# A change to a kernel

A Trainium2 kernel in raw Bass. Each change is traced through the code before it is run; then its result is given, and at the end why.

## The inputs

The reference program's inputs, by name, type and shape:

~~~text
x: float32 [100000, 32]
src: int32 [25000]
dst: int32 [25000]
edge_attr_10: float32 [25000, 10]
edge_attr_3: float32 [25000, 3]
edge_weight: float32 [25000]
L0_gnn_W1: float32 [10, 16]
L0_gnn_W2: float32 [16, 896]
L1_gnn_Wq: float32 [4, 32, 32]
L1_gnn_Wk: float32 [4, 32, 32]
L1_gnn_Wv: float32 [4, 32, 32]
L1_gnn_Wout: float32 [32, 32]
~~~

## The kernel

This version passes the check below. Parts that the changes do not touch are left out, as marked.

~~~python
import numpy as np
import concourse.bass as bass
from concourse import mybir
from contextlib import ExitStack
F32 = mybir.dt.float32
I32 = mybir.dt.int32
BF16 = mybir.dt.bfloat16
F16 = mybir.dt.float16
ALU = mybir.AluOpType
ACT = mybir.ActivationFunctionType
AX = mybir.AxisListType.X
P = 128
FEAT = 32
# ... lines 14 to 23 left out
def build_gnn(nc, x, src, dst, attr10, attr3, weight, W1, W2, Wq, Wk, Wv, Wout, out):
    N = x.shape[0]
    E = src.shape[0]
    GA = 7
    T = -(-E // P)
    T = -(-T // (4 * GA)) * (4 * GA)
    TAIL = E - (P - 1) * T
    NG = T // GA
# ... lines 32 to 39 left out
    KU = SLOTS * VU
    TACT = 3
# ... lines 42 to 44 left out
    DP = 124
    RPP = N // DP
    DR = -(-RPP // NG)
    ND = NG
    DLAST = RPP - (ND - 1) * DR
    DREM = N - DP * RPP
    assert 0 < TAIL <= T and NG % 2 == 0 and GA % 2 == 1 and NCH % 2 == 1 and T % GA == 0 and 0 < DLAST < DR and DREM <= DP and HEADS == 4
    assert N <= 4 * 25600 and UNITS * GA == CH * NCH
    HALF = T // 2
    CT = 14
    NCHUNK = T // CT
    PAIRS = CT // 2
    HALVES = (range(0, PAIRS // 2), range(PAIRS // 2, PAIRS))
    assert NCHUNK * CT == T and CT % 2 == 0 and HALF <= P and 2 * T <= 512
    NONE_ROW = P * T
# ... lines 60 to 68 stand in the diff
    LEAD1 = 4
    AHEAD = 23
    LEAD2 = 8
    NPS = NCHUNK - C1
    NB = 4
    BW = NB * GA
    NBLK = NG // NB
    assert NBLK * NB == NG
    assert ND == 2 * NP and 1 < NPS < NP - 1
    ctx = ExitStack()
    with ctx:
        def sb(name, shape, dt=F32):
            return ctx.enter_context(nc.sbuf_tensor(name, shape, dt))
        def pb(name, cols=512):
            return ctx.enter_context(nc.psum_tensor(name, [P, cols], F32))
        def sem(name):
            return ctx.enter_context(nc.semaphore(name))
        def part(area, at, *dims, parts=P):
            n = int(np.prod(dims))
            v = area[0:parts, at:at + n]
            names = "abcd"[:len(dims)]
            return v.rearrange(f"p ({' '.join(names)}) -> p {' '.join(names)}", **dict(zip(names, dims))) \
                if len(dims) > 1 else v
# ... lines 92 to 102 left out
        is_last = sb("is_last", [P, T])
        holds = sb("holds", [P, T])
# ... lines 105 to 113 left out
        run = sb("run", [P, T, FEAT])
        agg = sb("agg_or_stacks", [P, T * FEAT])
        h1d_area = sb("h1d_or_products", [P, T * FEAT])
        run_flat = run[:, :, :].rearrange("p t f -> p (t f)")
        aggr = part(agg, 0, T, FEAT)
        h1d = part(h1d_area, 0, T, FEAT)
        at = 0
        stack = part(agg, at, SLOTS * NR * ROW // 2).bitcast(BF16).rearrange("p (n s c) -> p n s c", s=SLOTS, c=VU)
        at += SLOTS * NR * ROW // 2
        stackT = [part(agg, at, UNITS * GA * P // 2, parts=KU).bitcast(BF16).rearrange("c (u e) -> c u e", e=P),
# ... lines 124 to 135 left out
        assert at <= T * FEAT
        hflat = hrow.rearrange("p t u c -> p (t u) c")
        assert ROW * 2 == UNITS * VU
        prod = part(h1d_area, 0, 2 * GA, HID, OG)
        at = 2 * GA * HID * OG
# ... lines 141 to 144 left out
        assert at <= T * FEAT
# ... lines 146 to 160 left out
        at = HEADS * T
# ... lines 162 to 169 left out
        assert at <= 4 * HEADS * T
        at = 0
# ... lines 172 to 181 left out
        assert at <= T * FEAT
        yflagT = sameT
        late = sb("halves_or_steps", [P, CT * P // 2 + 4 * T])
        first_half = part(late, 0, 2 * TACT, HID // 2, OG)
        vb = sb("src_everywhere", [P, CT * P])
        steps = part(late, 0, CT * P // 2).bitcast(F16)
# ... lines 188 to 191 left out
        bias_q = sb("bias_of_src", [P, T])
        greater = sb("counts_greater", [P, T])
        found_i = sb("found_i", [P, CT], I32)
        found_f = sb("found_f", [P, 2, CT])
        xin = sb("xin", [P, 2, DR, FEAT])
        dcen = sb("dcen", [P, DR, FEAT])
        dsqr = sb("dsqr", [P, DR, FEAT])
        dstat = sb("dstat", [P, 4, DR])
        ident = sb("ident", [P, P])
        identb = sb("identb", [P, P], BF16)
        eps = sb("eps", [P, 1])
        wscale = sb("wscale", [P, 1])
        w1bd = sb("w1bd", [GA * EMB, GA * HID])
        w_s = sb("w2_scalar_stacks", [KU, 2, HID, OG], BF16)
        w_v = sb("w2_vector_stack", [KU, HID, MOUT], BF16)
# ... lines 207 to 213 stand in the diff
        carry = sb("carry", [P, 2, FEAT])
        flagT = sb("flagT", [FEAT, 3, P])
        keepT = sb("keepT", [FEAT, 2, P])
        farT = sb("farT", [FEAT, 4, P])
        endT = sb("endT", [FEAT, 2, P])
        carryT = sb("carryT", [FEAT, 2, P])
        first_far = stat_d[:, 0, :]
        last_far = stat_d[:, 1, :]
        at = 0
        dst_i = part(run_flat, at, T).bitcast(I32)
        at += T
        dprev_i = part(run_flat, at, T).bitcast(I32)
        at += T
        dstep = part(run_flat, at, T)
        at += T
# ... lines 229 to 236 left out
        src_turned = part(run_flat, at, 2, P, parts=HALF)
# ... lines 238 to 246 left out
        wqkvT = part(run_flat, at, 3, P, parts=FEAT)
        at += 3 * P
        wout = part(run_flat, at, FEAT, parts=FEAT)
        at += FEAT
        gu = part(run_flat, at, 2, P, parts=FEAT)
        at += 2 * P
        assert at <= T * FEAT
        at = 0
        w2s = part(h1d_area, at, HID, OG, parts=SC)
        at += HID * OG
        w2d = part(h1d_area, at, HID, MOUT, parts=VU)
        at += HID * MOUT
        w2e = part(h1d_area, at, HID, MOUT, parts=VU)
        at += HID * MOUT
        w2v = part(h1d_area, at, HID, MOUT, parts=VU)
        at += HID * MOUT
        w2s_rest = part(h1d_area, at, HID, OG, parts=SC)
        at += HID * OG
        w2v_rest = part(h1d_area, at, HID, MOUT, parts=VU)
        at += HID * MOUT
        w2s_part = part(h1d_area, at, 3 * HID * OG // 2, parts=SC).bitcast(BF16).rearrange(
            "p (a j o) -> p a j o", a=3, o=OG)
        at += 3 * HID * OG // 2
        w2v_part = part(h1d_area, at, 3 * HID * MOUT // 2, parts=VU).bitcast(BF16).rearrange(
            "p (a j o) -> p a j o", a=3, o=MOUT)
        at += 3 * HID * MOUT // 2
        zero_row = part(h1d_area, at, FEAT)
        at += FEAT
        assert at <= 2 * GA * HID * OG
        small = pb("small")
        turn = [pb("turnA"), pb("turnB")]
        tens = [pb("tens0", 1024), pb("tens1", 1024)]
# ... lines 279 to 284 stand in the diff
        at += T
        first_run_p = part(sums, at, T)
        at += T
        assert at <= 512
        ysum = part(small, 0, GA, FEAT)
        ytmp = part(small, GA * FEAT, FEAT, GA)
        assert 2 * GA * FEAT <= 512
        s_pad = sem("edge_list_pads_set")
        s_padf = sem("feature_pads_set")
        s_dst = sem("dst_loaded")
        s_src = sem("src_loaded")
        s_prev = sem("dst_before_loaded")
        s_borders = sem("borders_loaded")
        s_feat = sem("edge_features_loaded")
        s_wz = sem("weight_buffers_zeroed")
# ... lines 300 to 351 left out
        s_embS = sem("emb_on_sbuf")
        s_hps = sem("hidden_product_ready")
        s_hid = sem("hidden_ready")
        s_xl = [sem("dense_rows_loaded0"), sem("dense_rows_loaded1")]
# ... lines 356 to 385 left out
        s_q = sem("query_ready")
# ... lines 387 to 409 left out
        def cols(ap, g, n=GA):
            return ap[:, g * n:(g + 1) * n]
        def past(g, n):
            return g > n
        def fits(g):
            return g < NG
        def spread(ap, axis, dims):
            full = [slice(None)] * (len(ap.shape) + 1)
            full[axis] = None
            return ap[tuple(full)].to_broadcast(dims)
# ... lines 420 to 427 left out
        def _(sp):
# ... lines 429 to 445 left out
            for place, which in enumerate((0, 0, 1, 1, 2, 0)):
# ... lines 447 to 450 left out
            xrows = x[0:DP * RPP, :].rearrange("(p r) f -> p (r f)", p=DP)
            orows = out[0:DP * RPP, :].rearrange("(p r) f -> p (r f)", p=DP)
            def rows_of(d):
                return DLAST if d == ND - 1 else DR
            def slice_of(rows, d, n):
                return rows[:, d * (DR * FEAT):(d * DR + n) * FEAT]
            def load(d):
                n = rows_of(d)
                if d > 1:
                    sp.wait_ge(s_dout[d % 2], d // 2 * 16)
                sp.dma_start(xin[0:DP, d % 2, 0:n, :].rearrange("p r f -> p (r f)"), slice_of(xrows, d, n)
                             ).then_inc(s_xl[d % 2], 16)
                if n == DLAST:
                    sp.dma_start(xin[0:DREM, d % 2, DLAST, :], x[DP * RPP:N, :]).then_inc(s_xl[d % 2], 16)
            def store(d):
                n = rows_of(d)
                sp.wait_ge(s_ddone, d + 1)
                sp.dma_start(slice_of(orows, d, n), xin[0:DP, d % 2, 0:n, :].rearrange("p r f -> p (r f)")
                             ).then_inc(s_dout[d % 2], 16)
                if n == DLAST:
                    sp.dma_start(out[DP * RPP:N, :], xin[0:DREM, d % 2, DLAST, :]).then_inc(s_dout[d % 2], 16)
            def store_runs(i):
                a, b = MARKS[i] * GA, MARKS[i + 1] * GA
                sp.wait_ge(s_runc, MARKS[i + 1])
                sp.dma_start(rs_rows[:, a:b], run[:, a:b]).then_inc(s_rs, 16)
            load(0)
            load(1)
# ... lines 478 to 483 left out
            src_flat = src_cols.rearrange("(o t) e -> o (t e)", o=1)
            def spread_src(c):
                rows = src_flat[:, c * (CT * P):(c + 1) * (CT * P)]
                sp.dma_start(vb[:, :], rows.to_broadcast([P, CT * P])).then_inc(s_vb, 16)
            spread_src(0)
            for g, d in SLICE1.items():
                store(d)
                load(d + 2)
                if g in MARKS[1:]:
                    store_runs(MARKS.index(g) - 1)
            store_runs(len(MARKS) - 2)
            for c in range(1, C1 + 1):
                sp.wait_ge(s_S, c)
                spread_src(c)
# ... lines 498 to 503 stand in the diff
                    spread_src(g // 2 + (C1 + 1))
                if g in SLICE2:
                    store(SLICE2[g])
                if g - 2 in SLICE2 and SLICE2[g - 2] + 2 < ND:
                    load(SLICE2[g - 2] + 2)
            sp.wait_ge(s_dout[0], 16 * (ND // 2))
            sp.wait_ge(s_dout[1], 16 * (ND // 2 + 1))
        @block.gpsimd
        def _(pool):
            nc.gpsimd.memset(ident[:], 0.0).then_inc(s_id0, 1)
            nc.gpsimd.iota(row_base[:], [[0, 1]], base=0, channel_multiplier=T).then_inc(s_base, 1)
            nc.gpsimd.iota(no_row_i[:], [[0, 1]], base=NONE_ROW, channel_multiplier=1).then_inc(s_base, 1)
            pool.wait_ge(s_id0, 1)
            nc.gpsimd.affine_select(out=ident[:], in_=ident[:], compare_op=ALU.not_equal, fill=1.0, base=0,
                                    pattern=[[-1, P]], channel_multiplier=1).then_inc(s_id, 1)
            pool.wait_ge(s_id, 1)
            nc.gpsimd.tensor_copy(identb[:], ident[:]).then_inc(s_id, 1)
            def paced(t):
                if t == 10:
                    pool.wait_ge(s_gsb, 1)
# ... lines 524 to 539 left out
            for t in range(T):
# ... lines 541 to 544 left out
                for side, idx in enumerate((idx_s, idx_d)):
# ... lines 546 to 558 left out
            for t in range(T):
                c, i = t // CT, t % CT
# ... lines 561 to 567 left out
                nc.gpsimd.indirect_dma_start(
                    aggr[:, t, :], None, rs, bass.IndirectOffsetOnAxis(ap=ridx[:, t:t + 1], axis=0)
                ).then_inc(s_rsg[g % LEAD2], 16)
            pool.wait_ge(s_dout[0], 16 * (ND // 2))
            pool.wait_ge(s_dout[1], 16 * (ND // 2 + 1))
            for t in range(T):
                if t % GA == 0:
                    pool.wait_ge(s_orow, t // GA + 1)
                nc.gpsimd.indirect_dma_start(
                    out, bass.IndirectOffsetOnAxis(ap=sidx[:, t:t + 1], axis=0), aggr[:, t, :], None,
# ... lines 578 to 586 left out
        def _(act):
            act.wait_ge(s_wz, 1)
            loads = []
            def load(dest, source):
                act.dma_start(dest, source).then_inc(s_wl, 16)
                loads.append(1)
            w2_rows = W2.rearrange("j (i u w) -> i u j w", i=7, w=MOUT)
            WA_S, WB_S, WA_G, WB_G, WC, WD, WE = range(7)
            load(w2d, w2_rows[WD])
            load(w2e, w2_rows[WE])
            for rows, plan in ((slice(0, VU), (WA_S, WA_G, WC)), (slice(VU, SC), (WB_S, WB_G, WE))):
                for col, which in enumerate(plan):
                    load(w2s[rows, :, col * MOUT:(col + 1) * MOUT], w2_rows[which])
            for t in range(GA):
                load(w1bd[t * EMB:(t + 1) * EMB, t * HID:(t + 1) * HID], W1)
            for a, w in enumerate((Wq, Wk, Wv)):
                load(wqk[:, a, :], w.rearrange("h f o -> (h f) o"))
            load(wout, Wout)
            assert len(loads) == N_LOADS
# ... lines 606 to 628 left out
            def dense_square(d):
                act.wait_ge(s_dcen, d + 1)
                nc.scalar.activation(dsqr[0:DP], dcen[0:DP], ACT.Square).then_inc(s_dsq, 1)
            def dense_deviation(d):
                act.wait_ge(s_dvar, d + 1)
                nc.scalar.activation(dstat[0:DP, 2, :], dstat[0:DP, 1, :], ACT.Sqrt, bias=eps[0:DP, 0:1],
                                     scale=1.0 / FEAT).then_inc(s_dstd, 1)
            def stage_emb(n):
                nc.scalar.copy(embB[:], cols(emb, n)).then_inc(s_embB, 1)
            def take_emb(n):
                act.wait_ge(s_embT, n + 1)
                nc.scalar.copy(embT[:], small[0:GA * EMB, 0:P]).then_inc(s_embS, 1)
            def hidden(n, b):
# ... lines 642 to 644 left out
                nc.scalar.activation(hid[:, b].rearrange("p t j -> p (t j)"), small[:, P:P + GA * HID], ACT.Relu,
                                     scale=2.0 ** 0.5 / (4 * EMB ** 0.5)).then_inc(s_hid, 1)
            def first_parts(n):
                act.wait_ge(s_h, n + 1)
                nc.scalar.copy(stack[:, :, 0:SLOTS:2, :], spread(hflat, 2, [P, UNITS * GA, 3, VU])).then_inc(s_hi, 1)
            def second_parts(n):
                act.wait_ge(s_r1, n + 1)
                nc.scalar.copy(stack[:, :, 1:4:2, :], spread(rest, 2, [P, UNITS * GA, 2, VU])).then_inc(s_mid, 1)
# ... lines 653 to 657 left out
            def multiply(g, b):
# ... lines 659 to 661 left out
                bank = tens[(b + TACT) % 2][:, :].rearrange("p (a c) -> p a c", a=2)
                for j in range(HID):
                    last = nc.scalar.activation(prod[:, 2 * TACT:2 * TACT + 2, j, :], bank[:, :, j * OG:(j + 1) * OG],
                                                ACT.Copy, scale=hid[:, b, TACT, j:j + 1])
                last.then_inc(s_tact, 1)
            def flags(g, b):
                if past(g, 1):
                    act.wait_ge(s_run, g - 1)
                nc.scalar.copy(sameT[:, b, :, 1:], cols(same, g)[:, None, :].to_broadcast([P, FEAT, GA])
                               ).then_inc(s_same, 1)
            def gates(g):
                act.wait_ge(s_vmix, g + 1)
                nc.scalar.activation(gate[:, 0], outs[:, :, 0:VU], ACT.Tanh).then_inc(s_tanh, 1)
            def keep_run(g, b):
                act.wait_ge(s_run, g + 1)
                nc.scalar.copy(cols(run, g), runT[:, b, :, 1:].rearrange("p f t -> p t f")).then_inc(s_runc, 1)
            act.wait_ge(s_flags, 1)
            stage_emb(0)
            square(0)
            deviation(0)
            first_parts(0)
            second_parts(0)
            take_emb(0)
# ... lines 685 to 693 stand in the diff
                if next1:
                    first_parts(g + 1)
                    take_emb(g + 1)
                if past(g, 0):
                    gates(g - 1)
                if next1:
                    second_parts(g + 1)
                if next2:
                    stage_emb(g + 2)
                multiply(g, b)
                if next2:
                    square(g + 2)
                if g in SLICE1:
                    dense_square(SLICE1[g])
# ... lines 708 to 712 left out
                if g in SLICE1:
                    dense_deviation(SLICE1[g])
# ... lines 715 to 730 left out
                group(k, 1)
            group(NP - 1, 0)
            group(NP - 1, 1)
            gates(NG - 1)
            keep_run(NG - 1, 1)
            def compare(c, pairs):
                of = cols(bias_q, c, CT)
                to = cols(greater, c, CT)
                for i in pairs:
                    act.wait_ge(s_diff, c * PAIRS + (i + 1))
                    bank = (sums, turn[1])[i % 2]
                    for j in range(2):
                        t = 2 * i + j
                        last = nc.scalar.activation(below[:, t % 4], bank[:, j * T:(j + 1) * T], ACT.Sigmoid,
                                                    bias=of[:, t:t + 1], scale=256.0, accum_out=to[:, t:t + 1])
# ... lines 746 to 751 stand in the diff
                nc.scalar.activation(cols(h1d, j, BW), cols(h1d, j, BW), ACT.Relu).then_inc(s_dq, 1)
            dst_square(0)
            dst_square(1)
            def src_square(g, b):
                act.wait_ge(s_bc, g + 1)
                if past(g, 1):
                    act.wait_ge(s_bv, g - 1)
                nc.scalar.activation(q1s[:, b], c1s[:, b], ACT.Square)
                nc.scalar.activation(cols(aggr, g), c1s[:, b], ACT.Relu).then_inc(s_bq, 1)
            def stage_rows(g):
                nc.scalar.copy(rows_blk.rearrange("p (t f) -> p t f", f=FEAT), cols(h1d, g)).then_inc(s_hdB, 1)
            def take_turned(g, b):
                act.wait_ge(s_hdT, g + 1)
                if past(g, 1):
                    act.wait_ge(s_q, g - 1)
                nc.scalar.copy(rowsT[:, b, 0, :], turn[0][:, 0:P])
                nc.scalar.copy(rowsT[0:3 * FEAT, b, 1, :], turn[0][0:3 * FEAT, P:2 * P]).then_inc(s_hdS, 1)
            def group2(k, b, found):
                g = k * 2 + b
                if g % NB == 0 and g // NB + 2 < NBLK:
                    dst_square(g // NB + 2)
                if g in SLICE2:
                    dense_square(SLICE2[g])
                if g in SLICE2:
                    dense_deviation(SLICE2[g])
                if g == NG - 7:
# ... lines 778 to 785 left out
            def dst_deviation():
                act.wait_ge(s_dv, NBLK)
                nc.scalar.activation(stat_d[:, 2, :], stat_d[:, 2, :], ACT.Sqrt, bias=eps[:, 0:1],
# ... lines 789 to 804 left out
            act.wait_ge(s_bv, NG)
            nc.scalar.activation(stat_d[:, 3, :], stat_d[:, 3, :], ACT.Sqrt, bias=eps[:, 0:1],
# ... lines 807 to 809 left out
            def take_weighted(g, b):
# ... lines 811 to 813 left out
                nc.scalar.copy(zT[:, b, 0:4, :].rearrange("c t e -> c (t e)"), tens[b][:, 0:4 * P])
                nc.scalar.copy(zT[:, b, 4:GA, :].rearrange("c t e -> c (t e)"), tens[b][:, 4 * P:GA * P]
                               ).then_inc(s_zS, 1)
            def output_flags(g, b):
                act.wait_ge(s_yfree, g + 1)
                nc.scalar.copy(yflagT[:, b, :, 1:], cols(same, g)[:, None, :].to_broadcast([P, FEAT, GA])
# ... lines 820 to 829 left out
        def _(pe):
# ... lines 831 to 836 left out
            for a in range(3):
                mm = nc.tensor.transpose(small[0:FEAT, a * P:(a + 1) * P], crossing[:, a, :], ident[:])
# ... lines 839 to 855 left out
            def turn_emb(n):
# ... lines 857 to 859 left out
                nc.tensor.transpose(small[0:GA * EMB, 0:P], embB[:].rearrange("p t c -> p (t c)"), ident[:]
                                    ).then_inc(s_embT, 1)
            def hidden_product(n):
# ... lines 863 to 865 left out
                nc.tensor.matmul(small[:, P:P + GA * HID], embT[:], w1bd[:], start=True, stop=True).then_inc(s_hps, 1)
            def turn_units(n, b, chunks):
                pe.wait_ge(s_lo, n + 1)
                for c in chunks:
                    if past(n, 0) or c > 1:
                        pe.wait_ge(s_turned, n * NCH + (c - 1))
                    bank = turn[(b + c) % 2][0:KU, :].bitcast(BF16)
                    for i in range(CH):
                        mm = nc.tensor.transpose(bank[:, i * P:(i + 1) * P],
                                                 stack[:, c * CH + i].rearrange("p s c -> p (s c)"), identb[:])
                    mm.then_inc(s_turn, 1)
            def product(g, b, t):
# ... lines 878 to 884 left out
                bank = tens[(b + t) % 2]
                for i, u in enumerate((0, UNITS - 1)):
                    nc.tensor.matmul(bank[:, 0:HID * OG], stackT[b][:, UNITS * t + u, :],
                                     w_s[:, i].rearrange("c j o -> c (j o)"), start=(i == 0), stop=(i == 1))
                vec = bank[:, 512:512 + HID * OG].rearrange("p (j o) -> p j o", o=OG)
# ... lines 890 to 939 left out
            sum_first(NG - 1)
            sum_rest(NG - 1)
            def search(c, pairs):
                pe.wait_ge(s_S, c + 1)
                for i in pairs:
# ... lines 945 to 948 left out
                    bank = (sums, turn[1])[i % 2]
                    for j in range(2):
# ... lines 951 to 953 left out
                        nc.tensor.matmul(bank[:, j * T:(j + 1) * T], of, dhi[:], start=True, stop=False)
                        mm = nc.tensor.matmul(bank[:, j * T:(j + 1) * T], of, dlo[:], start=False, stop=True)
                    mm.then_inc(s_diff, 1)
            def cross(n, done):
                pe.wait_ge(s_ends, done + 1)
                if done == 0:
                    pe.wait_ge(s_firsts, 16)
                nc.tensor.transpose(small[0:n, 0:P], ends[:, 0, 0:n], ident[:])
                nc.tensor.transpose(small[0:n, P:2 * P], ends[:, 1, 0:n], ident[:]).then_inc(s_endT, 1)
                pe.wait_ge(s_carT, done + 1)
                nc.tensor.transpose(small[:, 2 * P:2 * P + n], carryT[0:n, 0, :], ident[0:n, 0:n])
                nc.tensor.transpose(small[:, 2 * P + FEAT:2 * P + FEAT + n], carryT[0:n, 1, :],
                                    ident[0:n, 0:n]).then_inc(s_car, 1)
            pe.wait_ge(s_tanh, NG)
            pe.wait_ge(s_vmix, NG)
# ... lines 969 to 978 left out
            def query(g, b):
# ... lines 980 to 982 left out
                nc.tensor.matmul(tens[b][:, 0:4 * P], rowsT[:, b, 0, :],
                                 gbd[:, :, :].rearrange("p t e -> p (t e)"), start=True, stop=True)
                nc.tensor.matmul(tens[b][:, 4 * P:GA * P], rowsT[0:3 * FEAT, b, 1, :],
                                 gbd[0:3 * FEAT, 0:3, :].rearrange("p t e -> p (t e)"),
                                 start=True, stop=True).then_inc(s_q, 1)
# ... lines 988 to 1008 left out
            def turn_weighted(g, b):
# ... lines 1010 to 1012 left out
                else:
                    pe.wait_ge(s_qfree, NG)
                for t in range(GA):
                    mm = nc.tensor.transpose(tens[b][:, t * P:(t + 1) * P], zbuf[:, b, t, :], ident[:])
# ... lines 1017 to 1040 left out
        def _(dve):
# ... lines 1042 to 1061 left out
            v.memset(dstat[:], 1.0)
# ... lines 1063 to 1077 left out
            v.tensor_reduce(length2, v3, AX, ALU.add).then_inc(s_vsq, 1)
# ... lines 1079 to 1084 left out
            v.tensor_copy(holds[:, 0:T - 1], same[:, 1:T])
            v.memset(holds[:, T - 1:T], 1.0)
            v.tensor_scalar(is_last[:], same[:, 1:T + 1], -1.0, 1.0, ALU.mult, ALU.add)
# ... lines 1088 to 1106 left out
            v.tensor_reduce(row_basef[:, 1:2], first_run[:], AX, ALU.add)
# ... lines 1108 to 1111 left out
            v.tensor_copy(flagT[:], small[0:FEAT, 0:3 * P].rearrange("p (a e) -> p a e", a=3))
# ... lines 1113 to 1121 left out
            v.reciprocal(length2, length)
            v.drain()
            v.tensor_tensor(unit, unit, spread(length2, 2, [P, T, 3]), ALU.mult)
# ... lines 1125 to 1131 left out
            for which in range(3):
                for whole, left, parts in ((w2s, w2s_rest, w2s_part), (w2v, w2v_rest, w2v_part)):
                    v.tensor_copy(parts[:, which], whole if which == 0 else left)
                v.drain()
                for whole, left, parts in ((w2s, w2s_rest, w2s_part), (w2v, w2v_rest, w2v_part)):
                    if which < 2:
                        v.tensor_tensor(left, whole if which == 0 else left, parts[:, which], ALU.subtract)
                v.drain()
            v.drain().then_inc(s_w2p, 1)
            def row_sums(k, b):
                n = k * 2 + b
                dve.wait_ge(s_gath[n % LEAD1], (n // LEAD1 + 1) * (16 * NR))
                v.tensor_reduce(stat[:, 0, :], cols(xs, n).rearrange("p t s f -> p (t s) f"), AX, ALU.add)
            def centre(n):
                v.scalar_tensor_tensor(cen, cols(xs, n).rearrange("p t s f -> p (t s) f"), float(FEAT),
                                       spread(stat[:, 0, :], 2, [P, NR, FEAT]), ALU.mult, ALU.subtract
                                       ).then_inc(s_cen, 1)
            def variance(n):
                dve.wait_ge(s_sq, n + 1)
                v.tensor_reduce(stat[:, 1, :], sqr, AX, ALU.add).then_inc(s_var, 1)
            def normalize(n):
                dve.wait_ge(s_std, n + 1)
                v.reciprocal(stat[:, 3, :], stat[:, 2, :])
# ... lines 1155 to 1158 left out
                v.tensor_tensor(hrow[:, :, 0, :].rearrange("p t (s u) -> p t s u", s=2), ends_of[:, :, :, 0:MOUT],
                                spread(scale_of, 3, [P, GA, 2, MOUT]), ALU.mult)
# ... lines 1161 to 1165 left out
                v.tensor_tensor(vprod, hrow[:, :, 1:4, :].rearrange("p t k c -> p t c k"),
                                spread(cols(unit, n), 2, [P, GA, VU, 3]), ALU.mult)
                v.drain()
                v.tensor_reduce(hrow[:, :, 4, :], vprod, AX, ALU.add).then_inc(s_h, 1)
# ... lines 1170 to 1177 left out
                dve.wait_ge(s_tact, g + 1)
                v.tensor_tensor(prod[:, 2 * TACT:, 0:HID // 2, :], prod[:, 2 * TACT:, 0:HID // 2, :],
                                prod[:, 2 * TACT:, HID // 2:, :], ALU.add).then_inc(s_half2, 1)
            def halve(g):
                v.drain()
                if past(g, 0):
                    dve.wait_ge(s_sumA, g)
                v.tensor_tensor(first_half, prod[:, 0:2 * TACT, 0:HID // 2, :],
                                prod[:, 0:2 * TACT, HID // 2:, :], ALU.add).then_inc(s_half, 1)
            def multiply(g, b, t):
                dve.wait_ge(s_tens, g * GA + (t + 1))
                if t == 0:
                    dve.wait_ge(s_hid, g + 1)
                v.tensor_tensor(
                    prod[:, 2 * t:2 * t + 2],
                    tens[(b + t) % 2][:, :].rearrange("p (a c) -> p a c", a=2)[:, :, 0:HID * OG].rearrange(
                        "p a (j o) -> p a j o", o=OG),
                    hid[:, b, t, :][:, None, :, None].to_broadcast([P, 2, HID, OG]), ALU.mult).then_inc(s_tfree, 1)
# ... lines 1196 to 1214 stand in the diff
                v.tensor_tensor(xin[0:DP, d % 2], xin[0:DP, d % 2], dcen[0:DP], ALU.add).then_inc(s_ddone, 1)
            row_sums(0, 0)
            v.drain()
            centre(0)
            dve.wait_ge(s_prev, 32)
            v.tensor_scalar(dpart, dstf[:], float(N), None, ALU.min)
            v.tensor_copy(dstep, dprev_i)
            v.tensor_copy(first_dst[:], dstf[:, 0:1])
            v.drain()
            v.memset(first_dst[0:1, :], -1.0)
            v.tensor_tensor(dstep, dpart, dstep, ALU.subtract)
            v.drain()
            v.tensor_copy(dstep_i, dstep)
            v.drain()
            v.tensor_scalar(dpart_i, dstep_i, 9, None, ALU.arith_shift_right)
            v.drain()
            v.tensor_copy(dpart, dpart_i)
            v.drain()
            v.tensor_scalar(dhi[:], dpart, 128.0, None, ALU.mult)
            v.scalar_tensor_tensor(dstep, dpart, -512.0, dstep, ALU.mult, ALU.add)
            v.drain()
            v.tensor_scalar(dlo[:], dstep, 0.25, None, ALU.mult)
            v.drain().then_inc(s_free0, 1)
            variance(0)
# ... lines 1239 to 1248 stand in the diff
                                spread(cols(unit, g), 2, [P, GA, MOUT, 3]), ALU.mult)
                v.tensor_copy(msgT[:, :, 0:1], runT[:, 1 - b, :, GA:])
                v.drain()
                v.tensor_tensor(vmix[:], vmix[:], outs[:, :, OG:].rearrange("p t (k w) -> p t w k", k=3), ALU.add
                                ).then_inc(s_vmix, 1)
            def messages(g, b):
                dve.wait_ge(s_tanh, g + 1)
                v.tensor_tensor(gate[:, 1], gate[:, 0], spread(cols(wn, g), 2, [P, GA, VU]), ALU.mult)
                v.drain()
                v.tensor_copy(msgT[:, 0:MOUT, 1:].rearrange("p f t -> p t f"), gate[:, 1, :, 0:MOUT])
                v.tensor_tensor(msgT[:, MOUT:, 1:].rearrange("p (w k) t -> p t w k", k=3), vmix[:],
                                spread(gate[:, 1, :, MOUT:], 3, [P, GA, MOUT, 3]), ALU.mult)
                v.drain()
                dve.wait_ge(s_same, g + 1)
                if past(g, 1):
# ... lines 1264 to 1269 left out
            def group(k, b):
# ... lines 1271 to 1280 left out
                if g - 1 in SLICE1:
                    dense_scale(SLICE1[g - 1])
                    dense_add(SLICE1[g - 1])
# ... lines 1284 to 1287 left out
                if g in SLICE1:
                    dense_sums(SLICE1[g])
# ... lines 1290 to 1295 left out
                if g in SLICE1:
                    if not past(g, 0):
                        v.drain()
                    dense_centre(SLICE1[g])
# ... lines 1300 to 1307 left out
                if g in SLICE1:
                    dense_variance(SLICE1[g])
# ... lines 1310 to 1317 left out
            halve_rest(NG - 1)
            outputs(NG - 1, 1)
            messages(NG - 1, 1)
            def search_steps(c):
# ... lines 1322 to 1324 left out
                else:
                    dve.wait_ge(s_sumA, NG)
                v.tensor_scalar(steps[:], vb[:], first_dst[:, 0:1], None, ALU.is_ge).then_inc(s_S, 1)
            def decode(c):
                dve.wait_ge(s_cnt, (c + 1) * PAIRS)
                above, parts = cols(greater, c, CT), parts_of
                v.tensor_copy(found_i[:], above)
                v.drain()
                v.tensor_copy(found_f[:, 0], found_i[:])
                v.drain()
                v.tensor_tensor(found_f[:, 1], above, found_f[:, 0], ALU.subtract)
                v.scalar_tensor_tensor(found_f[:, 0], parts, float(T), found_f[:, 0], ALU.mult, ALU.subtract)
                v.drain()
                v.tensor_scalar(found_f[:, 1], found_f[:, 1], 0.00124, None, ALU.is_gt)
                v.drain()
                v.scalar_tensor_tensor(found_f[:, 0], found_f[:, 0], no_row[:, 1:2], found_f[:, 1], ALU.add, ALU.mult)
                v.drain()
# ... lines 1342 to 1347 stand in the diff
                    v.memset(endT[0:n, 1, P - 1:P], -FAR)
                f0, f1 = (farT[0:n, 0], farT[0:n, 1]) if far else (flagT[0:n, 0], flagT[0:n, 1])
                k0, k1 = (farT[0:n, 2], farT[0:n, 3]) if far else (keepT[0:n, 0], keepT[0:n, 1])
                op = ALU.add if far else ALU.mult
                v.tensor_tensor(endT[0:n, 0, 1:P], f0[:, 1:P], small[0:n, 0:P - 1], op)
                v.tensor_tensor(endT[0:n, 1, 0:P - 1], f1[:, 0:P - 1], small[0:n, P + 1:2 * P], op)
                v.drain()
                init = -FAR if far else 0.0
                op1 = ALU.max if far else ALU.add
                v.tensor_tensor_scan(carryT[0:n, 0, :], k0, endT[0:n, 0, :], init, op, op1)
                v.tensor_tensor_scan(carryT[0:n, 1, ::-1], k1[:, ::-1], endT[0:n, 1, ::-1], init, op, op1)
                v.drain().then_inc(s_carT, 1)
                dve.wait_ge(s_car, done + 1)
                v.tensor_copy(carry[:, :, 0:n], small[:, 2 * P:2 * P + 2 * FEAT].rearrange(
                    "p (a n) -> p a n", a=2)[:, :, 0:n])
                if far:
                    v.memset(endT[0:n, 0, 0:1], 0.0)
# ... lines 1365 to 1370 stand in the diff
            v.tensor_tensor(fixrow[:], ends[:, 1, :], carry[:, 0, :], ALU.add).then_inc(s_fix, 1)
# ... lines 1372 to 1382 stand in the diff
                    search_steps(2 + f // 10)
# ... lines 1384 to 1397 stand in the diff
                v.tensor_reduce(cols(stat_d[:, 2, :], j, BW), cols(run, j, BW), AX, ALU.add).then_inc(s_dv, 1)
            dst_centre(0)
            dst_centre(1)
            decode(4)
            dst_variance(0)
            dst_variance(1)
            def source_rows(k, b):
                g = k * 2 + b
# ... lines 1406 to 1415 stand in the diff
                if found and b == 0:
                    search_steps(k + C1)
                if g in SLICE2:
                    dense_sums(SLICE2[g])
                    v.drain()
                    dense_centre(SLICE2[g])
                if g % NB == 0 and g // NB + 2 < NBLK:
                    dst_centre(g // NB + 2)
                if g % NB == 2 and g // NB + 2 < NBLK:
                    dst_variance(g // NB + 2)
                dve.wait_ge(s_bq, g + 1)
                v.tensor_reduce(cols(stat_d[:, 3, :], g), q1s[:, b], AX, ALU.add).then_inc(s_bv, 1)
                if g in SLICE2:
                    dense_variance(SLICE2[g])
                if fits(g + 1):
                    source_rows(k + b, 1 - b)
                if g in SLICE2:
                    dense_scale(SLICE2[g])
                v.drain()
                dve.wait_ge(s_q, g + 1)
                v.tensor_tensor(hprod, tens[b][:, 0:GA * P].rearrange("p (t h f) -> p t h f", t=GA, h=HEADS),
                                spread(cols(aggr, g), 2, [P, GA, HEADS, FEAT]), ALU.mult).then_inc(s_qfree, 1)
                if g in SLICE2:
                    dense_add(SLICE2[g])
                v.drain()
                v.tensor_reduce(cols(score.rearrange("p h t -> p t h"), g), hprod, AX, ALU.add)
                if found and b == 1:
                    decode(k + C1)
                if g == NG - 4:
                    prepare()
            rows_scale, src_scale, both_scale = stat_d[:, 2, :], stat_d[:, 3, :], bias_q
            def prepare():
                dve.wait_ge(s_bd, 1)
                v.reciprocal(rows_scale, rows_scale)
                v.tensor_scalar(first_far, first_run[:], FAR, -FAR, ALU.mult, ALU.add)
                v.tensor_scalar(last_far, last_run[:], FAR, -FAR, ALU.mult, ALU.add)
                v.tensor_copy(first_run_p, first_run[:])
                v.drain()
                v.tensor_copy(rows_scale_p, rows_scale)
            source_rows(0, 0)
            group2(0, 0, True)
            group2(0, 1, True)
            for k in range(1, NPS):
                group2(k, 0, True)
                group2(k, 1, True)
            for k in range(NPS, NP - 1):
                group2(k, 0, False)
                group2(k, 1, False)
            group2(NP - 1, 0, False)
            group2(NP - 1, 1, False)
            dve.wait_ge(s_bd, 2)
            v.reciprocal(src_scale, src_scale)
            v.drain()
            v.tensor_tensor(both_scale[:], src_scale, rows_scale, ALU.mult)
            v.drain()
            v.tensor_tensor(score, score, spread(both_scale[:], 1, [P, HEADS, T]), ALU.mult)
            v.drain()
# ... lines 1473 to 1481 left out
            for a, far_at in ((0, first_far), (1, last_far)):
                for h in range(HEADS):
                    v.scalar_tensor_tensor(seg_m[:, h, :], far_at, carry[:, a, h:h + 1], seg_m[:, h, :], ALU.add, ALU.max)
# ... lines 1485 to 1501 left out
            v.tensor_tensor(seg_m, seg_m, spread(src_scale, 1, [P, HEADS, T]), ALU.mult)
            cross(HEADS, 2, False)
            for a, run_at in ((0, first_run), (1, last_run)):
                for h in range(HEADS):
                    v.scalar_tensor_tensor(seg_b[:, h, :], run_at[:], carry[:, a, h:h + 1], seg_b[:, h, :], ALU.mult,
                                           ALU.add)
                v.drain()
            def weighted(g, b):
                at = slice(g * GA, (g + 1) * GA)
                v.reciprocal(share[:, b], seg_b[:, :, at])
# ... lines 1512 to 1516 left out
                v.tensor_tensor(zbuf[:, b].rearrange("p t (h f) -> p t h f", h=HEADS),
                                spread(cols(aggr, g), 2, [P, GA, HEADS, FEAT]),
                                share[:, b].rearrange("p h t -> p t h")[:, :, :, None]
                                .to_broadcast([P, GA, HEADS, FEAT]), ALU.mult).then_inc(s_z, 1)
            def group3(k, b):
# ... lines 1522 to 1526 left out
                v.tensor_tensor(ysum, cols(h1d, g), spread(cols(rows_scale_p, g), 2, [P, GA, FEAT]), ALU.mult)
# ... lines 1528 to 1532 left out
                v.tensor_tensor(ysum, ysum, cols(x1d, g), ALU.add)
# ... lines 1534 to 1537 left out
                v.tensor_tensor(ytmp, yrowT[:, :, 1:], spread(cols(first_run_p, g), 1, [P, FEAT, GA]), ALU.mult)
                v.drain()
                v.tensor_tensor(yfirst, yfirst, ytmp, ALU.add)
                v.tensor_tensor(cols(aggr, g), yrunT[:, b, :, 1:].rearrange("p f t -> p t f"), ysum,
# ... lines 1542 to 1552 left out
            v.tensor_copy(ends[:, 0, :], yrunT[:, (NG - 1) % 2, :, GA])
            v.tensor_reduce(ends[:, 1, :], yfirst, AX, ALU.add)
# ... lines 1555 to 1559 left out
            v.tensor_tensor(fixrow[:], fixrow[:], carry[:, 0, :], ALU.add).then_inc(s_fix, 1)
# ... lines 1561 to 1577 left out
~~~

## The check

Each version is built for the chip and then run in the instruction-level simulator with its race detector on. The run must end, and the outputs must be finite and agree with the reference within bounds. A version can fail by a data race, a semaphore race, a deadlock, NaN or inf, wrong values, a read of memory that it has not written, or a refusal by the build. The simulator fills memory that was never written with NaN and refuses most reads of bytes that still belong to an earlier tile.

## Change 1, to the kernel above

~~~diff
--- before.py
+++ after.py
@@ -60,9 +60,10 @@
     rs = nc.dram_tensor("run_sums", [P * T + P, FEAT], F32, kind="Internal").ap()
     src_cols = nc.dram_tensor("src_by_columns", [T, P], F32, kind="Internal").ap()
     NP = NG // 2
-    SLICE1 = {g: d for d, g in enumerate(g for g in range(NG) if g % 4 != 3)}
-    SLICE2 = {g: len(SLICE1) + d for d, g in enumerate(g for g in range(NG) if g % 4 == 1)}
-    assert len(SLICE1) + len(SLICE2) == ND
+    SLICE1 = {g: d for d, g in enumerate(g for g in range(-1, NG) if g not in (2, 5, 8, 11, 14, 17, 20, 22, 24, 27))}
+    GAP = (len(SLICE1), len(SLICE1) + 1)
+    SLICE2 = {g: len(SLICE1) + 2 + d for d, g in enumerate(g for g in range(NG) if g % 4 == 1)}
+    assert len(SLICE1) + 2 + len(SLICE2) == ND
     MARKS = (0, 10, 18, NG - 2, NG)
     assert all(m in SLICE1 for m in MARKS[1:-1])
     C1 = 5
@@ -207,7 +208,6 @@
         gbd = sb("gbd", [P, 4, P])
         ust = sb("ust", [P, FEAT])
         stat = sb("stat", [P, 4, NR])
-        stat_b = sb("stat_b", [P, 2, 4, GA])
         stat_d = part(late, CT * P // 2, 4, T)
         fixrow = sb("fixrow", [P, FEAT])
         ends = sb("ends", [P, 2, FEAT])
@@ -279,6 +279,18 @@
         sums = pb("sums")
         outs = sums[:, 0:GA * OUTS].rearrange("p (t o) -> p t o", o=OUTS)
         parts_of = small[:, 384:384 + CT]
+        at = 384 + CT
+        dsum = part(small, at, DR, parts=DP)
+        at += DR
+        drec = part(small, at, DR, parts=DP)
+        at += DR
+        src_sum = part(small, at, 2, GA)
+        at += 2 * GA
+        dst_sum = part(small, at, BW)
+        at += BW
+        assert at <= 512
+        is_last_p = part(tens[0], 0, T)
+        holds_p = part(tens[0], T, T)
         share = part(sums, 0, 2, HEADS, GA)
         at = 2 * HEADS * GA
         rows_scale_p = part(sums, at, T)
@@ -498,6 +510,12 @@
                 if c == 1:
                     sp.wait_ge(s_fixd, 16)
                     sp.dma_start(run[:, :, :], rs_rows).then_inc(s_back, 16)
+                if c == 2:
+                    store(GAP[0])
+                    load(GAP[0] + 2)
+                    store(GAP[1])
+                if c == 3:
+                    load(GAP[1] + 2)
             for g in range(NG):
                 if g % 2 == 0 and g // 2 + C1 < NCHUNK - 1:
                     sp.wait_ge(s_S, g // 2 + (C1 + 1))
@@ -685,9 +703,11 @@
             stage_emb(1)
             hidden(0, 0)
             turned(0, 0, range(2))
+            dense_square(0)
             square(1)
             turned(0, 0, range(2, NCH))
             deviation(1)
+            dense_deviation(0)
             def group(k, b):
                 g = k * 2 + b
                 next1, next2 = fits(g + 1), fits(g + 2)
@@ -746,6 +766,9 @@
                     last.then_inc(s_cnt, 1)
             for c in range(C1):
                 compare(c, range(PAIRS))
+                if c < len(GAP):
+                    dense_square(GAP[c])
+                    dense_deviation(GAP[c])
             def dst_square(j):
                 act.wait_ge(s_dc, j + 1)
                 nc.scalar.activation(cols(run, j, BW), cols(h1d, j, BW), ACT.Square)
@@ -1196,19 +1219,19 @@
             def dense_sums(d):
                 pieces = 1 if d == ND - 1 else 0
                 dve.wait_ge(s_xl[d % 2], (d // 2 + 1 + pieces) * 16)
-                v.tensor_reduce(dstat[0:DP, 0, :], xin[0:DP, d % 2], AX, ALU.add)
+                v.tensor_reduce(dsum, xin[0:DP, d % 2], AX, ALU.add)
             def dense_centre(d):
                 v.scalar_tensor_tensor(dcen[0:DP], xin[0:DP, d % 2], float(FEAT),
-                                       spread(dstat[0:DP, 0, :], 2, [DP, DR, FEAT]),
+                                       spread(dsum, 2, [DP, DR, FEAT]),
                                        ALU.mult, ALU.subtract).then_inc(s_dcen, 1)
             def dense_variance(d):
                 dve.wait_ge(s_dsq, d + 1)
                 v.tensor_reduce(dstat[0:DP, 1, :], dsqr[0:DP], AX, ALU.add).then_inc(s_dvar, 1)
             def dense_scale(d):
                 dve.wait_ge(s_dstd, d + 1)
-                v.reciprocal(dstat[0:DP, 3, :], dstat[0:DP, 2, :])
-                v.drain()
-                v.scalar_tensor_tensor(dcen[0:DP], dcen[0:DP], 0.0, spread(dstat[0:DP, 3, :], 2, [DP, DR, FEAT]),
+                v.reciprocal(drec, dstat[0:DP, 2, :])
+                v.drain()
+                v.scalar_tensor_tensor(dcen[0:DP], dcen[0:DP], 0.0, spread(drec, 2, [DP, DR, FEAT]),
                                        ALU.max, ALU.mult)
             def dense_add(d):
                 v.drain()
@@ -1239,10 +1262,14 @@
             normalize(0)
             first_rest(0)
             third_part(0)
+            dense_sums(0)
+            v.drain()
+            dense_centre(0)
             row_sums(0, 1)
             v.drain()
             centre(1)
             variance(1)
+            dense_variance(0)
             def outputs(g, b):
                 dve.wait_ge(s_sumB, g + 1)
                 v.tensor_tensor(vmix[:], spread(outs[:, :, VU:OG], 3, [P, GA, MOUT, 3]),
@@ -1342,6 +1369,10 @@
                 v.tensor_scalar(cols(ridx, c, CT), found_f[:, 0], no_row[:, 0:1], None, ALU.add).then_inc(s_ridx, 1)
             def cross(n, done, far):
                 v.drain().then_inc(s_ends, 1)
+                if done == 0:
+                    dense_sums(GAP[0])
+                    v.drain()
+                    dense_centre(GAP[0])
                 dve.wait_ge(s_endT, done + 1)
                 if far:
                     v.memset(endT[0:n, 0, 0:1], -FAR)
@@ -1365,6 +1396,8 @@
                     v.memset(endT[0:n, 1, P - 1:P], 0.0)
                 v.drain()
             search_steps(0)
+            v.tensor_copy(is_last_p, is_last[:])
+            v.tensor_copy(holds_p, holds[:])
             v.drain()
             v.tensor_copy(ends[:, 0, :], runT[:, (NG - 1) % 2, :, GA])
             cross(FEAT, 0, False)
@@ -1372,11 +1405,18 @@
             decode(0)
             search_steps(1)
             v.tensor_scalar(same_far[:], same[:], FAR, -FAR, ALU.mult, ALU.add)
+            dense_variance(GAP[0])
+            dense_scale(GAP[0])
+            dense_add(GAP[0])
+            dense_sums(GAP[1])
+            v.drain()
+            dense_centre(GAP[1])
+            dense_variance(GAP[1])
             dve.wait_ge(s_back, 16)
-            v.tensor_tensor(run[:, :, :], run[:, :, :], spread(is_last[:], 2, [P, T, FEAT]), ALU.mult)
+            v.tensor_tensor(run[:, :, :], run[:, :, :], spread(is_last_p, 2, [P, T, FEAT]), ALU.mult)
             v.drain()
             for f in range(FEAT):
-                v.tensor_tensor_scan(run[:, ::-1, f], holds[:, ::-1], run[:, ::-1, f], carry[:, 1, f:f + 1],
+                v.tensor_tensor_scan(run[:, ::-1, f], holds_p[:, ::-1], run[:, ::-1, f], carry[:, 1, f:f + 1],
                                      ALU.mult, ALU.add)
                 if f in (0, 10, 20):
                     decode(1 + f // 10)
@@ -1384,14 +1424,16 @@
             v.drain()
             assert C1 == 5
             x1d = xs[:, :, 1, :]
+            dense_scale(GAP[1])
+            dense_add(GAP[1])
             def dst_centre(j):
                 at = cols(x1d, j, BW)
                 v.tensor_tensor(at, at, cols(run, j, BW), ALU.add)
                 v.drain()
-                v.tensor_reduce(cols(stat_d[:, 0, :], j, BW), at, AX, ALU.add)
+                v.tensor_reduce(dst_sum, at, AX, ALU.add)
                 v.drain()
                 v.scalar_tensor_tensor(cols(h1d, j, BW), at, float(FEAT),
-                                       spread(cols(stat_d[:, 0, :], j, BW), 2, [P, BW, FEAT]),
+                                       spread(dst_sum, 2, [P, BW, FEAT]),
                                        ALU.mult, ALU.subtract).then_inc(s_dc, 1)
             def dst_variance(j):
                 dve.wait_ge(s_dq, j + 1)
@@ -1406,10 +1448,10 @@
                 dve.wait_ge(s_rsg[g % LEAD2], (g // LEAD2 + 1) * (16 * GA))
                 v.tensor_tensor(cols(aggr, g), cols(aggr, g), cols(xs, g)[:, :, 0, :], ALU.add)
                 v.drain()
-                v.tensor_reduce(stat_b[:, b, 0, :], cols(aggr, g), AX, ALU.add)
+                v.tensor_reduce(src_sum[:, b], cols(aggr, g), AX, ALU.add)
                 v.drain()
                 v.scalar_tensor_tensor(c1s[:, b], cols(aggr, g), float(FEAT),
-                                       spread(stat_b[:, b, 0, :], 2, [P, GA, FEAT]), ALU.mult,
+                                       spread(src_sum[:, b], 2, [P, GA, FEAT]), ALU.mult,
                                        ALU.subtract).then_inc(s_bc, 1)
             def group2(k, b, found):
                 g = k * 2 + b
~~~

### Trace

**1. Hunks in order.**
- SLICE1 now runs from g = -1 and drops ten values. GAP is two dense slices set apart from SLICE1, and SLICE2 is numbered from `len(SLICE1) + 2`.
- `stat_b` is removed.
- `dsum`, `drec`, `src_sum` and `dst_sum` are new views of PSUM bank `small`. `is_last_p` and `holds_p` are views of the first bank of `tens[0]`.
- SP: at c == 2, `store(GAP[0])`, `load(GAP[0] + 2)`, `store(GAP[1])`; at c == 3, `load(GAP[1] + 2)`.
- ACT: square and deviation of slice 0 in the prologue, and of the GAP slices after compares 0 and 1.
- DVE: `dsum`/`drec` replace `dstat` rows 0 and 3; slice 0 goes in the prologue; GAP[0] sums go inside `cross`; the rest of GAP work goes around the scan loop; PSUM copies of flags are read; `dst_sum` and `src_sum` replace SBUF sums.

**2. Counts.** The count assert is (NG + 1 - 10) + 2 + NG/4 == NG, giving NG = 28, hence T = 196, NP = NCHUNK = 14 and NPS = 9. SLICE1 has 19 slices (0 to 18), GAP = (19, 20), and SLICE2 holds 21 to 27 at g = 1, 5, ..., 25. MARKS 10, 18 and 26 are all still in SLICE1. The slice numbers cover 0 to 27 once each.

**3. Do the PSUM views fit?** They start at 398. The fixed part is 14 + 28 = 42, plus 2·DR. With N ≤ 102400, RPP ≤ 825 and DR ≤ 30, so the end is at most 500 ≤ 512. The flag copies take 2·196 = 392 columns of one bank. Space is not the problem.

**4. Operand legality.** The Trainium skill's PSUM page allows a VectorE instruction one tensor input from PSUM. `dense_centre` reads `xin` in SBUF with `dsum` in PSUM; the scan reads `holds_p` in PSUM with `run` in SBUF; `source_rows` reads `aggr` with `src_sum`. Each has one. All writes are fp32, and only DVE touches these views, never GpSimd or DMA.

**5. Prologue cycle?** ACT `dense_square(0)` needs s_dcen = 1. DVE gives it after `third_part(0)`, needing only `load(0)`. DVE `variance(1)` needs `square(1)`, which ACT issues next; `dense_variance(0)` needs s_dsq = 1, given earlier. ACT `dense_deviation(0)` then gets s_dvar = 1. In group 0, `if g - 1 in SLICE1` holds for -1, so `dense_scale(0)` and `dense_add(0)` run. The chain advances. At g = 27 the same test finishes slice 18, so s_ddone reaches 19 there.

**6. Same-bank neighbours of `dsum`.** In phase 1 ACT reads `small` in `take_emb` and `hidden`, and PE writes it in `hidden_product`. `dense_sums(0)` waits only on `s_xl`, so no printed line orders its write to `small` against `take_emb(0)` or `hidden_product(0)`. In `cross`, `dense_sums(GAP[0])` stands after `s_ends` is raised and before `dve.wait_ge(s_endT, done + 1)`, so it may meet PE transposes into `small`. Bytes differ, but the skill's PSUM page says two engines on one bank and quadrant collide even at disjoint columns. This is a possible bank conflict, dependent on timing and on how the check treats disjoint columns; it stays open.

**7. `tens[0]` copies.** They follow `search_steps(0)`, whose printed branch waits `s_sumA` ≥ NG, after DVE consumed its products and waited `s_tact`. The next PE writer, `query`, works from rows that `stage_rows` copies out of `h1d`, written by `dst_centre` after the scans. The waits of `query` itself are left out.

**8. SP gap stores, values.** After SLICE1, slices up to 20 have been loaded. In the c loop:
- c = 1: s_S ≥ 1, `spread_src(1)`, wait `s_fixd`, reload `run`.
- c = 2: s_S ≥ 2, `spread_src(2)`, then `store(19)` waits s_ddone ≥ 20, `load(21)` waits s_dout[1] ≥ 160 (ten odd stores, 1 to 19), then `store(20)` waits s_ddone ≥ 21.
- c = 3: s_S ≥ 3, `spread_src(3)`, then `load(22)`.

Can s_ddone reach 20 there? DVE runs `search_steps(1)`, then `dense_variance(GAP[0])`, scale and add. ACT has done `dense_square(19)` and gives the deviation after compare(0). `store(19)` passes.

**9. Can s_ddone reach 21 while SP stands in c = 2?** The increment is in `dense_add(GAP[1])`. Before the scan loop DVE does only sums, centre and variance of slice 20. `dense_scale(GAP[1])` and `dense_add(GAP[1])` stand after the scan loop, beside `x1d = xs[:, :, 1, :]`. So the 21st increment requires all 32 scans to be issued, together with what the loop contains:
- f = 0: `decode(1)` and `search_steps(2)`. Chunk 2 was spread before SP reached the stores, so this can run and raise s_S to 3.
- f = 10: `decode(2)` and `search_steps(3)`. `search_steps(3)` compares `vb[:]`, which must hold chunk 3. The only line that brings it is `spread_src(3)` on SP at c = 3.
- f = 20: `search_steps(4)` needs `spread_src(4)` likewise.

SP is an in-order stream, stuck at `sp.wait_ge(s_ddone, d + 1)` with d = 20. It cannot issue `spread_src(3)` until that wait ends.

**10. Does another line break the cycle?** No other queue writes `vb`, and `spread_src` is called only on SP. The chunk-3 call precedes the later `for g in range(NG)` loop and follows `store(GAP[1])`. The wait of `search_steps` on `s_vb` falls in left-out lines, but the instruction reads a buffer filled by a DMA that raises `s_vb`. With that wait, SP waits for `dense_add(20)`, DVE waits for chunk 3, and neither moves. Without it, DVE would read chunk 2 in chunk 3's place, so the search would be wrong anyway.

**11. Remaining places.** SLICE2 loads are consistent: 21 and 22 from the gap, then 23 to 27 at g = 3, 7, 11, 15, 19. `dst_sum` and `src_sum` are written before each read with a drain between.

**12. Weighing.** The cycle in steps 8 to 10 does not depend on timing: s_ddone stops at 20 while SP needs 21, and chunk 3 is never spread. The bank sharing in step 6 lies earlier in the run, but is only possible. The forecast is a hang between SP and DVE around f = 10 of the scans, with a PSUM bank conflict as the rival.

Verdict before the run: it deadlocks (chance of passing: 4 in 100).

### Result

The version failed with a data race.

~~~text
PsumBankConflict: PSUM bank conflict (core 0): DVE WRITE(small) and the earlier PE WRITE(small) both use PSUM bank 0, partitions 0-31, and nothing orders them: the earlier instruction is PE instruction #18 and engine DVE is only synchronized with PE instructions through #16.
Prior Instruction I-5272 :  PE Matmult wait:S[emb_on_sbuf]>=1 out=[dt.float32@small_set+128:[[512, 128], [1, 112]]] in=[dt.float32@w1bd_set:[[112, 70], [1, 112]], dt.float32@embT_set:[[128, 70], [1, 128]]] start_tensor_calc=True stop_tensor_calc=True tile_size=(128, 128) tile_position=(0, 0)  update:S[hidden_product_ready]++1
Current Instruction I-10171 : DVE TensorReduce wait:S[dense_rows_loaded0]>=16 out=[dt.float32@small_set+398:[[512, 124], [1, 29]]] in=[dt.float32@xin_set:[[1856, 124], [32, 29], [1, 32]]] op=AluOpType.add axis=AxisListType.X 
~~~

## Trying a fix

Step 6 found it: `dense_sums(0)` writes `small` at 398, only 29 columns, beside PE's `hidden_product` write at 128, 112 columns; DVE knows PE through #16, not #18. `dsum` and `drec` go back to SBUF: `dstat` holds them again. Steps 8 to 10's late store moves too.

~~~diff
--- before.py
+++ after.py
@@ -281,8 +281,6 @@
         parts_of = small[:, 384:384 + CT]
         at = 384 + CT
-        dsum = part(small, at, DR, parts=DP)
-        at += DR
-        drec = part(small, at, DR, parts=DP)
-        at += DR
+        dsum = dstat[0:DP, 0, :]
+        drec = dstat[0:DP, 3, :]
         src_sum = part(small, at, 2, GA)
         at += 2 * GA
@@ -514,7 +512,6 @@
                     store(GAP[0])
                     load(GAP[0] + 2)
-                    store(GAP[1])
-                if c == 3:
-                    load(GAP[1] + 2)
+            store(GAP[1])
+            load(GAP[1] + 2)
             for g in range(NG):
                 if g % 2 == 0 and g // 2 + C1 < NCHUNK - 1:
~~~

Dense sums and reciprocals leave bank `small` in every phase, so PE and ACT no longer meet them there. SP spreads chunks 3 to 5 before waiting for slice 20, so the scans can finish and `dense_add(GAP[1])` can release it; `load(22)` still precedes g = 5. The main risk is `src_sum` or `dst_sum` in `small`, or the flag copies in `tens[0]`, meeting a left-out PE or ACT access. Passing is likely. Chance of passing: 77 in 100.

The patched version failed with a data race.

~~~text
PsumBankConflict: PSUM bank conflict (core 0): DVE WRITE(small) and the earlier PE WRITE(small) both use PSUM bank 0, partitions 0-31, and nothing orders them: the earlier instruction is PE instruction #2692 and engine DVE is only synchronized with PE instructions through #2652. Two engines may not access one 2048-byte PSUM bank within the same 32-partition quadrant at the same time, reads included and whether or not their bytes overlap (here partitions 0-127 on PE and 0-127 on DVE): the bank is one single-ported RAM per partition and the hardware does not arbitrate. On trn2 the NEFF runs to completion and NRT reports TRAINIUM_NC_ERROR_TYPE_PSUM_COLLISION (NRT_EXEC_COMPLETED_WITH_ERR, code 1004), a colliding read can return corrupted data and a colliding Activation or DVE write is mostly dropped; measured for every pairing of a PE write, an Activation read or write and a DVE read or write in one block, clean across quadrants and across banks. Order the two with a semaphore wait, or put them on different banks. (neuron-cc's scheduler fences such pairs, in a pass concourse does not run
~~~

### A second try, on top of the first

The `dense_sums(0)` conflict is gone; another, which it hid, shows. DVE writes `small` on partitions 0-127 with PE known through #2652, while PE's write there is #2692, 40 later; the message is cut before the instructions. `dsum` had 124 partitions, so the DVE write is likely `dst_sum` in `dst_centre(0)`. `search_steps(4)` at f = 20 released `search(4)`, while the last PE progress DVE took is `decode(3)`; `decode(4)` stands after both centres. `search` likely fills `parts_of` in `small` with a third matmul for each of 14 columns, 42 a chunk, which fits 40. The first patch left `dst_sum` and `src_sum` there. `source_rows` meets later chunks likewise. Both go back to SBUF: `stat_d` row 0 is free until `prepare`, and row 0 of `stat` since phase 1.

~~~diff
--- before.py
+++ after.py
@@ -283,8 +283,6 @@
         dsum = dstat[0:DP, 0, :]
         drec = dstat[0:DP, 3, :]
-        src_sum = part(small, at, 2, GA)
-        at += 2 * GA
-        dst_sum = part(small, at, BW)
-        at += BW
+        src_sum = stat[:, 0, :].rearrange("p (b t) -> p b t", b=2)
+        dst_sum = stat_d[:, 0, 0:BW]
         assert at <= 512
         is_last_p = part(tens[0], 0, T)
~~~

No new DVE sum remains in `small`, so the searches may write `parts_of` while rows are centred. The drain before each reduce guards the reused `dst_sum`; `stat` row 0 holds 2·GA = 14 values, if NR is 14 as its uses say, and the last `dst_centre` precedes `prepare`. What remains is a left-out user of `stat`, the `tens[0]` flag copies against a PE write, or a wait in the moved store. These look unlikely. Chance of passing: 85 in 100.

The patched version passed the check.

The run confirms that the whole patched version passes; it was not run on a chip. It cures the faults: the three sums and the reciprocals (`drec`) leave `small` for SBUF, which gives up the change's PSUM places for them. The gap slices and the `tens[0]` flag copies stay. Slice 20's store now follows the chunk loop. That move and `src_sum` were not tested alone. Try 2's third matmul per column guesses at left-out lines; likewise its reading of `stat` as free.

## Why change 1 failed

The rule that decides both conflicts comes from the message and the skill's PSUM page: order is judged by bank and quadrant, not by address. Before the change these sums lay in SBUF (`dstat`, `stat_d`, `stat_b`), so no PE write could meet them, and against other engines `dense_sums` needed only its load wait.

The second run showed that the same rule had to be met later in the run: free columns beside `parts_of` give a DVE write no protection while PE still writes that bank. That the DVE write there is `dst_sum` is inferred from a cut message, and that the PE writer is the search rests on left-out lines.

A chip would be harmed if the two overlap in time. The skill page states that a VectorE write colliding with a TensorE write in one bank and quadrant raises `PSUM_COLLISION` and is mostly dropped (at disjoint columns, measured on one host).

The trace in hindsight. Step 6 found the first pair: "no printed line orders its write to `small` against `take_emb(0)` or `hidden_product(0)`". It then called the conflict "dependent on timing", which is false for this check: missing order is a fact of the code, whatever the times. Its doubt about disjoint columns was answered by the second run's message ("whether or not their bytes overlap"); the PSUM page cited in that step says the same of the chip.

Step 12 ranked the later hang first, although step 6's pair stands in the prologue, long before the scans. Some waits of the DVE steps before it, such as those of `third_part(0)`, are left out, and it is the message that shows they do not order the matmul.

Step 6 looked only at the dense sums. Step 11 passed `dst_sum` and `src_sum` on their drains alone, which order DVE with itself and not with PE; the second run stopped on a DVE write to `small` that was likely `dst_sum`.

The hang of steps 8 to 10 is likely a further real fault, but no run showed it: the first conflict stopped the only version that had it, and the first try moved `store(GAP[1])` behind the chunk loop, where the patched version keeps it. Steps 2 and 3 hold; with DR = 29 the views ended at column 498.

To carry over. When a scratch tile moves from SBUF into spare columns of a PSUM bank that another engine still uses, look in every phase for a wait, or a chain of waits, that orders each access to the tile with each access of another engine to that bank and quadrant. Unused columns give no protection, and where no such order exists this check reports a conflict whatever the timing.
